# Reordered last batch and a per-row-tile, hand-scheduled epilogue for the GNN residual-norm kernel

A Trainium2 kernel in raw Bass, reviewed for correctness before it was run.

## The reference

~~~python
import numpy as np
import jax
import jax.numpy as jnp
def _softmax(x, axis=-1):
    return jax.nn.softmax(x, axis=axis)
def _gelu(x):
    return jax.nn.gelu(x, approximate=True)
def _silu(x):
    return jax.nn.silu(x)
def _sigmoid(x):
    return jax.nn.sigmoid(x)
def _layernorm(x, axis=-1, eps=1e-05):
    m = jnp.mean(x, axis=axis, keepdims=True)
    v = jnp.var(x, axis=axis, keepdims=True)
    return (x - m) / jnp.sqrt(v + eps)
def _scatter_add(tgt, idx, src, axis=0):
    return tgt.at[idx].add(src)
def _segment_sum(src, seg, n):
    return jax.ops.segment_sum(src, seg, n)
kernel_name = 'mk_adj_resnorm_d1_adj_r2_c05e53'
def setup_inputs(seed: int=0):
    np.random.seed(seed)
    _w = jnp.asarray
    def _rec_inputs():
        import jax
        import jax.numpy as jnp
        _gk = jax.random.key(seed)
        x = -0.0004039 + 1 * jax.random.normal(jax.random.fold_in(_gk, 1), (32, 256, 384), jnp.float32)
        _a = jax.random.bernoulli(jax.random.fold_in(_gk, 2), 0.03125, (32, 256, 256))
        _af = _a.astype(jnp.float32)
        adj = _af
        return (x, adj)
    x, adj = _rec_inputs()
    def _L0_gnn_setup():
        import jax, jax.numpy as jnp
        import numpy as np
        B, L, H = (8, 1024, 384)
        LN_EPS = 1e-12
        key = jax.random.key(seed)
        ks = jax.random.split(key, 10)
        hidden_state = jax.random.normal(ks[0], (B, L, H), dtype=jnp.float32)
        adjacency = jax.random.randint(ks[1], (B, L, L), 0, 2).astype(jnp.float32)
        bound = 1.0 / np.sqrt(H)
        W_left = jax.random.normal(ks[2], (H, H), dtype=jnp.float32) * np.sqrt(2.0 / (H + H))
        b_left = jax.random.uniform(ks[3], (H,), minval=-bound, maxval=bound, dtype=jnp.float32)
        W_self = jax.random.normal(ks[4], (H, H), dtype=jnp.float32) * np.sqrt(2.0 / (H + H))
        b_self = jax.random.uniform(ks[5], (H,), minval=-bound, maxval=bound, dtype=jnp.float32)
        W_right = jax.random.normal(ks[6], (H, H), dtype=jnp.float32) * np.sqrt(2.0 / (H + H))
        b_right = jax.random.uniform(ks[7], (H,), minval=-bound, maxval=bound, dtype=jnp.float32)
        gamma = jnp.ones((H,), dtype=jnp.float32)
        beta = jnp.zeros((H,), dtype=jnp.float32)
        return {'hidden_state': hidden_state, 'adjacency': adjacency, 'W_left': W_left, 'b_left': b_left, 'W_self': W_self, 'b_self': b_self, 'W_right': W_right, 'b_right': b_right, 'gamma': gamma, 'beta': beta}
    _L0_gnn_all = _L0_gnn_setup()
    _L0_gnn_in = {k: v for k, v in _L0_gnn_all.items() if k in ('W_left', 'b_left', 'W_self', 'b_self', 'W_right', 'b_right', 'gamma', 'beta')}
    del _L0_gnn_all
    return {'x': x, 'adj': adj, 'L0_gnn_W_left': _L0_gnn_in['W_left'], 'L0_gnn_b_left': _L0_gnn_in['b_left'], 'L0_gnn_W_self': _L0_gnn_in['W_self'], 'L0_gnn_b_self': _L0_gnn_in['b_self'], 'L0_gnn_W_right': _L0_gnn_in['W_right'], 'L0_gnn_b_right': _L0_gnn_in['b_right'], 'L0_gnn_gamma': _L0_gnn_in['gamma'], 'L0_gnn_beta': _L0_gnn_in['beta']}
def reference(x, adj, L0_gnn_W_left, L0_gnn_b_left, L0_gnn_W_self, L0_gnn_b_self, L0_gnn_W_right, L0_gnn_b_right, L0_gnn_gamma, L0_gnn_beta):
    import jax
    import jax.numpy as jnp
    def _L0_gnn_ref(hidden_state, adjacency, W_left, b_left, W_self, b_self, W_right, b_right, gamma, beta):
        import jax, jax.numpy as jnp
        import numpy as np
        B, L, H = (8, 1024, 384)
        LN_EPS = 1e-12
        h = hidden_state
        d = h.shape[-1]
        n = h.shape[1]
        u = jnp.einsum('bld,bmd->blm', h, h) / jnp.sqrt(jnp.asarray(d, h.dtype))
        p = jax.nn.softmax(u, axis=-1)
        delta = p * adjacency
        attn = delta / (jnp.sum(delta, axis=2, keepdims=True) + 1e-10)
        h_left = jnp.einsum('bld,ed->ble', h, W_left) + b_left
        h_self = jnp.einsum('bld,ed->ble', h, W_self) + b_self
        h_right = jnp.einsum('bld,ed->ble', h, W_right) + b_right
        i = jnp.arange(n)[:, None]
        j = jnp.arange(n)[None, :]
        attn_left = jnp.where(j > i, attn, 0.0)
        attn_right = jnp.where(j < i, attn, 0.0)
        diag_a = jnp.diagonal(attn, axis1=1, axis2=2)
        ctx = jnp.einsum('blm,bmd->bld', attn_left, h_left) + diag_a[..., None] * h_self + jnp.einsum('blm,bmd->bld', attn_right, h_right)
        mu = jnp.mean(ctx, axis=-1, keepdims=True)
        var = jnp.mean(jnp.square(ctx - mu), axis=-1, keepdims=True)
        o = (ctx - mu) / jnp.sqrt(var + LN_EPS) * gamma + beta
        return jax.nn.relu(o)
    x = _layernorm(x + _L0_gnn_ref(x, adj, L0_gnn_W_left, L0_gnn_b_left, L0_gnn_W_self, L0_gnn_b_self, L0_gnn_W_right, L0_gnn_b_right, L0_gnn_gamma, L0_gnn_beta), axis=-1)
    return x
_drawn_inputs = setup_inputs
def setup_inputs(seed=0):
    import zlib
    import numpy as np
    out = dict(_drawn_inputs(seed))
    spreads = {'L0_gnn_gamma': (1.0, 0.2), 'L0_gnn_beta': (0.0, 0.1)}
    factors = {'L0_gnn_b_self': 8.0}
    for name, (base, spread) in spreads.items():
        noise = np.random.default_rng([zlib.crc32(name.encode()), seed]).standard_normal(out[name].shape)
        drawn = base * np.exp(spread * noise) if base else spread * noise
        out[name] = jnp.asarray(drawn.astype(out[name].dtype))
    for name, factor in factors.items():
        out[name] = (out[name] * factor).astype(out[name].dtype)
    return out
~~~

## The kernel before

This version passed the check below.

~~~python
from contextlib import ExitStack
import concourse.bass as bass
from concourse import mybir
P = 128
UNROLL = 4
F32 = mybir.dt.float32
F32R = mybir.dt.float32r
ALU = mybir.AluOpType
ACT = mybir.ActivationFunctionType
AX = mybir.AxisListType.X
LN1_EPS = 1e-12
LN2_EPS = 1e-5
SUM_EPS = 1e-10
class Batch:
    def __init__(self, turn, u):
        self.turn, self.u = turn, u
        self.b = UNROLL * turn + u if isinstance(turn, int) else None
    def plus(self, d):
        return Batch(self.turn, self.u + d)
    def exists(self, batches):
        return self.b is None or 0 <= self.b < batches
    def n(self, per, c=0):
        return self.turn * (UNROLL * per) + (self.u * per + c)
    def slot(self, ring):
        return self.u % ring
    def loads(self, ring, c=0):
        return self.turn * (16 * UNROLL // ring) + 16 * (self.u // ring + c)
def every_batch(eng, batches, one):
    turns = batches // UNROLL
    for u in range(UNROLL):
        one(Batch(0, u))
    with eng.Fori(1, turns - 1) as turn:
        for u in range(UNROLL):
            one(Batch(turn, u))
    for u in range(UNROLL):
        one(Batch(turns - 1, u))
def gnn_resnorm(nc, x, x_t, adj, wt_left, b_left, wt_self, b_self, wt_right, b_right, gamma, beta, out):
    BATCHES, L, H = x.shape
    T = L // P
    C = H // P
    assert T == 2 and C == 3 and BATCHES % UNROLL == 0
    SCALE = 1.0 / float(H) ** 0.5
    LEFT, RIGHT, SELF = range(3)
    WARM_UP = 16
    GROUPS = [(LEFT, 0), (RIGHT, 0), (LEFT, 1), (RIGHT, 1), (SELF, 0), (SELF, 1)]
    NG, NSPLIT, PBANKS = 6, 4, 4
    BANK = 512
    ONE = H
    HE = H + 2
    R = 32
    Q = P // R
    FULL, MASK_LEFT, MASK_RIGHT = range(3)
    ATTEND = [
        [(MASK_LEFT, 0, 0), (MASK_RIGHT, 0, 1), (FULL, 1, 2)],
        [(FULL, 2, 1), (MASK_LEFT, 1, 2), (MASK_RIGHT, 1, 3)],
    ]
    with ExitStack() as ctx:
        def sb(name, shape, dt=F32):
            return ctx.enter_context(nc.sbuf_tensor(name, shape, dt))
        def psum(name, shape):
            return ctx.enter_context(nc.psum_tensor(name, shape, F32))
        def sem(name):
            return ctx.enter_context(nc.semaphore(name))
        ident = sb("ident", [P, P])
        zeros = sb("zeros", [P, HE], F32R)
        minus_half = sb("minus_half", [P, 2 * T])
        w_raw = [sb(f"w_raw{w}", [P, C, H]) for w in range(3)]
        w_hi = [sb(f"w_hi{w}", [P, C, H], F32R) for w in range(3)]
        w_lo = [sb(f"w_lo{w}", [P, C, H], F32R) for w in range(3)]
        bias = [sb(f"bias{w}", [P, HE]) for w in range(3)]
        gamma_sb = sb("gamma_sb", [P, H])
        beta_sb = sb("beta_sb", [P, H])
        x_sb = [sb(f"x_sb{i}", [P, T, H]) for i in range(UNROLL)]
        xt_sb = [sb(f"xt_sb{i}", [P, C, L]) for i in range(UNROLL)]
        adj_sb = [sb(f"adj_sb{i}", [P, T, L]) for i in range(UNROLL)]
        xt_hi = [sb(f"xt_hi{i}", [P, C, L], F32R) for i in range(UNROLL)]
        xt_lo = [sb(f"xt_lo{i}", [P, C, L], F32R) for i in range(UNROLL)]
        z_sum = [sb(f"z_sum{i}", [P, T]) for i in range(2)]
        diag = [sb(f"diag{i}", [P, T]) for i in range(2)]
        y_sb = [sb(f"y_sb{i}", [P, T, H]) for i in range(2)]
        out_sb = [sb(f"out_sb{i}", [P, T, H]) for i in range(2)]
        row_max = sb("row_max", [P, T])
        neg_max = sb("neg_max", [P, T])
        delta = sb("delta", [P, T, L])
        on_diag = sb("on_diag", [P, T, P])
        turned = sb("turned", [P, Q * T * T * R])
        dt_raw = sb("dt_raw", [P, Q, T * T, R])
        dt_full = sb("dt_full", [P, 2, T * T, P], F32R)
        dt_left = sb("dt_left", [P, 2, T, P], F32R)
        dt_right = sb("dt_right", [P, 2, T, P], F32R)
        proj_hi = sb("proj_hi", [P, NSPLIT, HE], F32R)
        proj_lo = sb("proj_lo", [P, NSPLIT, HE], F32R)
        stats1 = sb("stats1", [P, T, 6])
        stats2 = sb("stats2", [P, T, 6])
        moments = sb("moments", [P, 2 * T, 2])
        denom = sb("denom", [P, T])
        eps = sb("eps", [P, 2 * T])
        var_eps = sb("var_eps", [P, 2 * T])
        rstd = [sb(f"rstd{i}", [P, 2 * T]) for i in range(2)]
        shift = [sb(f"shift{i}", [P, 2 * T]) for i in range(2)]
        normed = sb("normed", [P, T, H])
        scaled = sb("scaled", [P, T, H])
        shifted = sb("shifted", [P, T, H])
        ps_scores = psum("ps_scores", [P, T, L])
        ps_warm = psum("ps_warm", [P, P])
        ps_proj = [psum(f"ps_proj{i}", [P, BANK]) for i in range(PBANKS)]
        ps_ctx = psum("ps_ctx", [P, T, BANK])
        x_loaded = [sem(f"x_loaded{i}") for i in range(UNROLL)]
        xt_loaded = [sem(f"xt_loaded{i}") for i in range(UNROLL)]
        adj_loaded = [sem(f"adj_loaded{i}") for i in range(UNROLL)]
        w_loaded = [sem(f"w_loaded{w}") for w in range(3)]
        biases_loaded = sem("biases_loaded")
        vectors_loaded = sem("vectors_loaded")
        stored = [sem(f"stored{i}") for i in range(2)]
        ident_zeroed = sem("ident_zeroed")
        ident_ready = sem("ident_ready")
        minus_half_ready = sem("minus_half_ready")
        zeros_ready = sem("zeros_ready")
        ones_ready = sem("ones_ready")
        moments_ready = sem("moments_ready")
        w_hi_ready = sem("w_hi_ready")
        w_lo_ready = [sem(f"w_lo_ready{w}") for w in range(3)]
        banks_opened = sem("banks_opened")
        scores_ready = sem("scores_ready")
        turned_ready = sem("turned_ready")
        turned_stored = sem("turned_stored")
        dt_loaded = sem("dt_loaded")
        proj_ready = sem("proj_ready")
        ctx_ready = sem("ctx_ready")
        xt_hi_ready = sem("xt_hi_ready")
        neg_max_ready = sem("neg_max_ready")
        exp_ready = sem("exp_ready")
        dt_hi_ready = sem("dt_hi_ready")
        proj_hi_ready = sem("proj_hi_ready")
        proj_seeded = sem("proj_seeded")
        ctx_seeded = sem("ctx_seeded")
        normed_ready = sem("normed_ready")
        out_ready = sem("out_ready")
        xt_lo_ready = sem("xt_lo_ready")
        row_max_ready = sem("row_max_ready")
        delta_ready = sem("delta_ready")
        diag_ready = sem("diag_ready")
        dt_lo_ready = sem("dt_lo_ready")
        proj_lo_ready = sem("proj_lo_ready")
        stats1_ready = sem("stats1_ready")
        moments1_ready = sem("moments1_ready")
        denom_ready = sem("denom_ready")
        eps_ready = sem("eps_ready")
        var_eps_ready = sem("var_eps_ready")
        shift_ready = sem("shift_ready")
        y_ready = sem("y_ready")
        stats2_ready = sem("stats2_ready")
        moments2_ready = sem("moments2_ready")
        triangles_ready = sem("triangles_ready")
        rstd_ready = sem("rstd_ready")
        scaled_ready = [sem(f"scaled_ready{t}") for t in range(T)]
        shifted_ready = [sem(f"shifted_ready{t}") for t in range(T)]
        x_rows = x.rearrange("b (t p) h -> b p t h", p=P)
        xt_rows = x_t.rearrange("b (c p) l -> b p c l", p=P)
        adj_rows = adj.rearrange("b (t p) m -> b p t m", p=P)
        out_rows = out.rearrange("b (t p) h -> b p t h", p=P)
        def bank(at, g):
            assert UNROLL * NG % PBANKS == 0
            return (at.u * NG + g) % PBANKS
        dt_dram = nc.dram_tensor("dt_dram", [P, Q * T * T * R], F32, kind="Internal")
        dt_rows = dt_dram.rearrange("(a c) (q e) -> q c a e", c=R, q=Q)
        block = ctx.enter_context(nc.Block())
        @block.sync
        def _(sp):
            def load(b, slot):
                sp.dma_start(xt_sb[slot][:], xt_rows[b]).then_inc(xt_loaded[slot], 16)
                sp.dma_start(x_sb[slot][:], x_rows[b]).then_inc(x_loaded[slot], 16)
                sp.dma_start(adj_sb[slot][:], adj_rows[b]).then_inc(adj_loaded[slot], 16)
            def turn(at):
                sp.wait_ge(turned_ready, at.n(1, 1))
                sp.dma_start(dt_dram[:], turned[:]).then_inc(turned_stored, 16)
                sp.wait_ge(turned_stored, at.n(16, 16))
                for q in range(Q):
                    sp.dma_start(dt_raw[q * R:(q + 1) * R].rearrange("p a k r -> p a (k r)"), dt_rows[q]).then_inc(dt_loaded, 16)
            sp.dma_start(xt_sb[0][:], xt_rows[0]).then_inc(xt_loaded[0], 16)
            biases = (b_left, b_right, b_self)
            for w, wt in ((LEFT, wt_left), (RIGHT, wt_right), (SELF, wt_self)):
                sp.dma_start(w_raw[w][:], wt.rearrange("(c p) e -> p c e", p=P)).then_inc(w_loaded[w], 16)
                if w == LEFT:
                    for v in range(3):
                        sp.dma_start(bias[v][:, 0:H], biases[v].partition_broadcast(P)).then_inc(biases_loaded, 16)
                    sp.dma_start(adj_sb[0][:], adj_rows[0]).then_inc(adj_loaded[0], 16)
                    sp.dma_start(xt_sb[1][:], xt_rows[1]).then_inc(xt_loaded[1], 16)
            for to, vector in ((gamma_sb, gamma), (beta_sb, beta)):
                sp.dma_start(to[:], vector.partition_broadcast(P)).then_inc(vectors_loaded, 16)
            sp.dma_start(adj_sb[1][:], adj_rows[1]).then_inc(adj_loaded[1], 16)
            for b in range(2):
                sp.dma_start(x_sb[b][:], x_rows[b]).then_inc(x_loaded[b], 16)
            turn(Batch(0, 0))
            for b in range(2, UNROLL):
                load(b, b)
            def store(at):
                sp.wait_ge(out_ready, at.n(T, T))
                sp.dma_start(out_rows[at.n(1)], out_sb[at.slot(2)][:]).then_inc(stored[at.slot(2)], 16)
            def one(at):
                ahead, behind, nxt = at.plus(2), at.plus(-2), at.plus(1)
                if behind.exists(BATCHES):
                    if ahead.exists(BATCHES):
                        sp.wait_ge(y_ready, behind.n(T, T))
                        load(ahead.n(1), ahead.slot(UNROLL))
                if nxt.exists(BATCHES):
                    turn(nxt)
                if behind.exists(BATCHES):
                    store(behind)
            every_batch(sp, BATCHES, one)
            end = Batch(BATCHES // UNROLL, 0)
            store(end.plus(-2))
            store(end.plus(-1))
            for s in stored:
                sp.wait_ge(s, 16 * (BATCHES // 2))
        @block.tensor
        def _(pe):
            def product(to, pairs, seeded):
                passes = [(s[i], m[j]) for s, m in pairs for i, j in ((0, 0), (0, 1), (1, 0))]
                for k, (stationary, moving) in enumerate(passes):
                    mm = nc.tensor.matmul(to, stationary, moving, start=(k == 0 and not seeded),
                                          stop=(k == len(passes) - 1), skip_group_check=seeded)
                return mm
            def xt(at, c, a, b):
                par = at.slot(UNROLL)
                return xt_hi[par][:, c, a:b], xt_lo[par][:, c, a:b]
            def scores(at):
                pe.wait_ge(xt_lo_ready, at.n(1, 1))
                if at.b != 0:
                    pe.wait_ge(delta_ready, at.n(1, 0))
                for t in range(T):
                    mm = product(ps_scores[:, t, :], [(xt(at, c, t * P, (t + 1) * P), xt(at, c, 0, L)) for c in range(C)], False)
                mm.then_inc(scores_ready, 1)
            def project(at, g):
                w, t = GROUPS[g]
                if at.b == 0 and t == 0:
                    pe.wait_ge(w_lo_ready[w], 1)
                pe.wait_ge(proj_seeded, at.n(NG, g + 1))
                product(ps_proj[bank(at, g)][:, 0:H],
                        [(xt(at, c, t * P, (t + 1) * P), (w_hi[w][:, c, :], w_lo[w][:, c, :])) for c in range(C)],
                        True).then_inc(proj_ready, 1)
            def attend(at, t):
                if t == 0:
                    pe.wait_ge(triangles_ready, at.n(2 * T, 2 * T))
                pe.wait_ge(ctx_seeded, at.n(T, t + 1))
                from_ = (dt_full, dt_left, dt_right)
                for which, blk, g in ATTEND[t]:
                    pe.wait_ge(proj_lo_ready, at.n(NSPLIT, g + 1))
                    hi, lo = (from_[which][:, half, blk, :] for half in range(2))
                    m_hi, m_lo = proj_hi[:, g, :], proj_lo[:, g, :]
                    for s, m in ((hi, m_hi), (hi, m_lo), (lo, m_hi)):
                        mm = nc.tensor.matmul(ps_ctx[:, t, 0:HE], s, m, start=False, stop=True, skip_group_check=True)
                mm.then_inc(ctx_ready, 1)
            pe.wait_ge(zeros_ready, 1)
            for to in (*(p[:, 0:HE] for p in ps_proj), *(ps_ctx[:, t, 0:HE] for t in range(T))):
                mm = nc.tensor.matmul(to, zeros[:, 0:P], zeros[:], start=True, stop=True)
            mm.then_inc(banks_opened, 1)
            pe.wait_ge(ident_ready, 1)
            for _ in range(WARM_UP):
                nc.tensor.transpose(ps_warm[:], ident[:], ident[:])
            first = Batch(0, 0)
            scores(first)
            def one(at):
                nxt = at.plus(1)
                project(at, 0)
                project(at, 1)
                if nxt.exists(BATCHES):
                    scores(nxt)
                for g in range(2, NG):
                    project(at, g)
                for t in range(T):
                    attend(at, t)
            every_batch(pe, BATCHES, one)
        @block.scalar
        def _(act):
            def split_xt(at):
                act.wait_ge(xt_loaded[at.slot(UNROLL)], at.loads(UNROLL, 1))
                nc.scalar.activation(xt_hi[at.slot(UNROLL)][:], xt_sb[at.slot(UNROLL)][:], ACT.Copy).then_inc(xt_hi_ready, 1)
            def exps(at):
                act.wait_ge(row_max_ready, at.n(1, 1))
                nc.scalar.activation(neg_max[:], row_max[:], ACT.Copy, scale=-SCALE).then_inc(neg_max_ready, 1)
                act.wait_ge(neg_max_ready, at.n(1, 1))
                for t in range(T):
                    nc.scalar.activation(ps_scores[:, t, :], ps_scores[:, t, :], ACT.Exp, bias=neg_max[:, t:t + 1],
                                         scale=SCALE, accum_out=z_sum[at.slot(2)][:, t:t + 1]).then_inc(exp_ready, 1)
            def seed_proj(at, g):
                w, _ = GROUPS[g]
                if g >= PBANKS:
                    act.wait_ge(proj_lo_ready, at.n(NSPLIT, g - PBANKS + 1))
                elif at.b != 0 and g + 2 < NSPLIT:
                    act.wait_ge(proj_lo_ready, at.n(NSPLIT, g + 2 + 1 - NSPLIT))
                elif at.b != 0:
                    act.wait_ge(ctx_seeded, at.n(T, g + 2 + 1 - NSPLIT - T))
                to = HE if w == SELF else H
                nc.scalar.activation(ps_proj[bank(at, g)][:, 0:to], bias[w][:, 0:to], ACT.Copy).then_inc(proj_seeded, 1)
            def split_proj(at, g):
                act.wait_ge(proj_ready, at.n(NG, g + 1))
                nc.scalar.activation(proj_hi[:, g, 0:H], ps_proj[bank(at, g)][:, 0:H], ACT.Copy).then_inc(proj_hi_ready, 1)
            def split_delta(at):
                act.wait_ge(dt_loaded, at.n(64, 64))
                nc.scalar.activation(dt_full[:, 0, :, :].rearrange("p k (a r) -> p k a r", a=Q),
                                     dt_raw[:].rearrange("p a k r -> p k a r"), ACT.Copy).then_inc(dt_hi_ready, 1)
            def seed_ctx(at, t):
                act.wait_ge(proj_ready, at.n(NG, NSPLIT + t + 1))
                if t == 0:
                    act.wait_ge(diag_ready, at.n(T, T))
                nc.scalar.activation(ps_ctx[:, t, 0:HE], ps_proj[bank(at, NSPLIT + t)][:, 0:HE], ACT.Copy,
                                     scale=diag[at.slot(2)][:, t:t + 1]).then_inc(ctx_seeded, 1)
            def normalise(at):
                act.wait_ge(shift_ready, at.n(1, 1))
                for t in range(T):
                    nc.scalar.activation(normed[:, t, :], ps_ctx[:, t, 0:H], ACT.Identity, bias=shift[at.slot(2)][:, t:t + 1],
                                         scale=rstd[at.slot(2)][:, t:t + 1]).then_inc(normed_ready, 1)
            def outputs(at):
                nxt = at.plus(1).slot(2)
                act.wait_ge(shift_ready, at.n(1, 2))
                if at.plus(-2).exists(BATCHES):
                    act.wait_ge(stored[at.slot(2)], at.loads(2, 0))
                for t in range(T):
                    nc.scalar.activation(out_sb[at.slot(2)][:, t, :], y_sb[at.slot(2)][:, t, :], ACT.Identity,
                                         bias=shift[nxt][:, T + t:T + t + 1], scale=rstd[nxt][:, T + t:T + t + 1]
                                         ).then_inc(out_ready, 1)
            first = Batch(0, 0)
            split_xt(first)
            act.wait_ge(banks_opened, 1)
            act.wait_ge(ones_ready, 1)
            act.wait_ge(w_loaded[LEFT], 16)
            nc.scalar.activation(w_hi[LEFT][:], w_raw[LEFT][:], ACT.Copy).then_inc(w_hi_ready, 1)
            act.wait_ge(biases_loaded, 3 * 16)
            for g in range(PBANKS):
                seed_proj(first, g)
            for w in (RIGHT, SELF):
                act.wait_ge(w_loaded[w], 16)
                nc.scalar.activation(w_hi[w][:], w_raw[w][:], ACT.Copy).then_inc(w_hi_ready, 1)
            exps(first)
            split_xt(first.plus(1))
            def one(at):
                nxt = at.plus(1)
                before, second, ahead = at.plus(-1), at.plus(-2), at.plus(2)
                split_proj(at, 0)
                split_delta(at)
                if before.exists(BATCHES):
                    normalise(before)
                split_proj(at, 1)
                seed_proj(at, 4)
                seed_proj(at, 5)
                if nxt.exists(BATCHES):
                    exps(nxt)
                split_proj(at, 2)
                split_proj(at, 3)
                if nxt.exists(BATCHES):
                    seed_proj(nxt, 0)
                seed_ctx(at, 0)
                if nxt.exists(BATCHES):
                    seed_proj(nxt, 1)
                if ahead.exists(BATCHES):
                    split_xt(ahead)
                seed_ctx(at, 1)
                if nxt.exists(BATCHES):
                    seed_proj(nxt, 2)
                if second.exists(BATCHES):
                    outputs(second)
                if nxt.exists(BATCHES):
                    seed_proj(nxt, 3)
            every_batch(act, BATCHES, one)
            end = Batch(BATCHES // UNROLL, 0)
            normalise(end.plus(-1))
            outputs(end.plus(-2))
            outputs(end.plus(-1))
        @block.vector
        def _(dve):
            def split_xt(at):
                dve.wait_ge(xt_hi_ready, at.n(1, 1))
                nc.vector.tensor_tensor(xt_lo[at.slot(UNROLL)][:], xt_sb[at.slot(UNROLL)][:],
                                        xt_hi[at.slot(UNROLL)][:].bitcast(F32), ALU.subtract).then_inc(xt_lo_ready, 1)
            def maxima(at):
                dve.wait_ge(scores_ready, at.n(1, 1))
                nc.vector.reduce_max(row_max[:], ps_scores[:], AX).then_inc(row_max_ready, 1)
            def deltas(at):
                dve.wait_ge(adj_loaded[at.slot(UNROLL)], at.loads(UNROLL, 1))
                dve.wait_ge(exp_ready, at.n(T, T))
                nc.vector.tensor_tensor(delta[:], ps_scores[:], adj_sb[at.slot(UNROLL)][:], ALU.mult).then_inc(delta_ready, 1)
            def turn(at):
                dve.wait_ge(delta_ready, at.n(1, 1))
                if at.b != 0:
                    dve.wait_ge(turned_stored, at.n(16, 0))
                nc.vector.transpose(turned[:].rearrange("p (q k r) -> p k q r", q=Q, k=T * T),
                                    delta[:].rearrange("p t (h q c) -> p (t h) q c", q=Q, c=R)).then_inc(turned_ready, 1)
            def diagonal(at):
                dve.wait_ge(delta_ready, at.n(1, 1))
                for t in range(T):
                    nc.vector.scalar_tensor_tensor(on_diag[:, t, :], delta[:, t, t * P:(t + 1) * P], 1.0, ident[:],
                                                   ALU.mult, ALU.mult, accum_out=diag[at.slot(2)][:, t:t + 1]
                                                   ).then_inc(diag_ready, 1)
            def split_proj(at, g):
                dve.wait_ge(proj_hi_ready, at.n(NSPLIT, g + 1))
                nc.vector.tensor_tensor(proj_lo[:, g, 0:H], ps_proj[bank(at, g)][:, 0:H],
                                        proj_hi[:, g, 0:H].bitcast(F32), ALU.subtract).then_inc(proj_lo_ready, 1)
            def split_delta(at):
                dve.wait_ge(dt_hi_ready, at.n(1, 1))
                lo, hi = (dt_full[:, half, :, :].rearrange("p k (a r) -> p k a r", a=Q) for half in (1, 0))
                nc.vector.tensor_tensor(lo, dt_raw[:].rearrange("p a k r -> p k a r"), hi.bitcast(F32),
                                        ALU.subtract).then_inc(dt_lo_ready, 1)
            def context_stats(at, t):
                dve.wait_ge(ctx_ready, at.n(T, t + 1))
                nc.vector.bn_stats(stats1[:, t, :], ps_ctx[:, t, 0:H]).then_inc(stats1_ready, 1)
            def norm_variances(at):
                dve.wait_ge(stats1_ready, at.n(T, T))
                nc.vector.scalar_tensor_tensor(denom[:], z_sum[at.slot(2)][:], SUM_EPS, ps_ctx[:, :, ONE], ALU.mult, ALU.add
                                               ).then_inc(denom_ready, 1)
                for t in range(T):
                    nc.vector.bn_aggr(moments[:, t, :], stats1[:, t, :]).then_inc(moments1_ready, 1)
                dve.wait_ge(denom_ready, at.n(1, 1))
                nc.vector.scalar_tensor_tensor(eps[:, 0:T], denom[:], LN1_EPS, denom[:], ALU.mult, ALU.mult
                                               ).then_inc(eps_ready, 1)
            def norm_var_eps(at, moments1, moments2):
                dve.wait_ge(moments1_ready, moments1)
                if moments2 is not None:
                    dve.wait_ge(moments2_ready, moments2)
                dve.wait_ge(eps_ready, moments1_eps(at))
                nc.vector.tensor_tensor(var_eps[:], moments[:, :, 1], eps[:], ALU.add).then_inc(var_eps_ready, 1)
            def moments1_eps(at):
                return at.n(1, 1)
            def norm_shift(at):
                dve.wait_ge(rstd_ready, at.n(1, 1))
                nc.vector.scalar_tensor_tensor(shift[at.slot(2)][:], moments[:, :, 0], -1.0, rstd[at.slot(2)][:], ALU.mult, ALU.mult
                                               ).then_inc(shift_ready, 1)
            def residual(at, t):
                dve.wait_ge(shifted_ready[t], at.n(1, 1))
                if t == 0:
                    dve.wait_ge(x_loaded[at.slot(UNROLL)], at.loads(UNROLL, 1))
                nc.vector.scalar_tensor_tensor(y_sb[at.slot(2)][:, t, :], shifted[:, t, :], 0.0, x_sb[at.slot(UNROLL)][:, t, :],
                                               ALU.max, ALU.add).then_inc(y_ready, 1)
            def residual_stats(at, t):
                dve.wait_ge(y_ready, at.n(T, t + 1))
                nc.vector.bn_stats(stats2[:, t, :], y_sb[at.slot(2)][:, t, :]).then_inc(stats2_ready, 1)
            def residual_moments(at):
                for t in range(T):
                    nc.vector.bn_aggr(moments[:, T + t, :], stats2[:, t, :]).then_inc(moments2_ready, 1)
            def split_weight(w):
                dve.wait_ge(w_hi_ready, w + 1)
                nc.vector.tensor_tensor(w_lo[w][:], w_raw[w][:], w_hi[w][:].bitcast(F32), ALU.subtract
                                        ).then_inc(w_lo_ready[w], 1)
            nc.vector.memset(zeros[:].bitcast(F32), 0.0).then_inc(zeros_ready, 1)
            nc.vector.memset(bias[SELF][:, ONE:ONE + 1], 1.0)
            nc.vector.memset(bias[SELF][:, ONE + 1:HE], 0.0).then_inc(ones_ready, 1)
            nc.vector.memset(proj_hi[:, :, ONE:ONE + 1].bitcast(F32), 1.0)
            nc.vector.memset(proj_hi[:, :, ONE + 1:HE].bitcast(F32), 0.0)
            nc.vector.memset(proj_lo[:, :, ONE:HE].bitcast(F32), 0.0)
            nc.vector.memset(eps[:], LN2_EPS)
            nc.vector.memset(moments[:], 1.0).then_inc(moments_ready, 1)
            first = Batch(0, 0)
            split_xt(first)
            split_weight(LEFT)
            split_weight(RIGHT)
            maxima(first)
            dve.wait_ge(moments_ready, 1)
            deltas(first)
            turn(first)
            dve.wait_ge(ident_ready, 1)
            diagonal(first)
            split_xt(first.plus(1))
            def one(at):
                before, second = at.plus(-1), at.plus(-2)
                nxt, ahead = at.plus(1), at.plus(2)
                if before.exists(BATCHES):
                    context_stats(before, 1)
                    norm_variances(before)
                    norm_var_eps(before, before.n(T, T), second.n(T, T) if second.exists(BATCHES) else None)
                split_proj(at, 0)
                if before.exists(BATCHES):
                    norm_shift(before)
                split_delta(at)
                split_proj(at, 1)
                if nxt.exists(BATCHES):
                    maxima(nxt)
                if before.exists(BATCHES):
                    residual(before, 0)
                    residual_stats(before, 0)
                if nxt.exists(BATCHES):
                    deltas(nxt)
                    turn(nxt)
                split_proj(at, 2)
                split_proj(at, 3)
                if nxt.exists(BATCHES):
                    diagonal(nxt)
                if before.exists(BATCHES):
                    residual(before, 1)
                    residual_stats(before, 1)
                if ahead.exists(BATCHES):
                    split_xt(ahead)
                if before.exists(BATCHES):
                    dve.wait_ge(stats2_ready, before.n(T, T))
                context_stats(at, 0)
                if before.exists(BATCHES):
                    residual_moments(before)
            every_batch(dve, BATCHES, one)
            end = Batch(BATCHES // UNROLL, 0)
            before, second = end.plus(-1), end.plus(-2)
            context_stats(before, 1)
            norm_variances(before)
            norm_var_eps(before, before.n(T, T), second.n(T, T))
            norm_shift(before)
            for t in range(T):
                residual(before, t)
                residual_stats(before, t)
            dve.wait_ge(stats2_ready, before.n(T, T))
            residual_moments(before)
            dve.wait_ge(moments2_ready, before.n(T, T))
            nc.vector.tensor_tensor(var_eps[:], moments[:, :, 1], eps[:], ALU.add).then_inc(var_eps_ready, 1)
            norm_shift(end)
        @block.gpsimd
        def _(pool):
            nc.gpsimd.memset(ident[:], 0.0).then_inc(ident_zeroed, 1)
            nc.gpsimd.memset(minus_half[:], -0.5).then_inc(minus_half_ready, 1)
            pool.wait_ge(ident_zeroed, 1)
            nc.gpsimd.affine_select(out=ident[:], in_=ident[:], compare_op=ALU.not_equal, fill=1.0, base=0,
                                    pattern=[[-1, P]], channel_multiplier=1).then_inc(ident_ready, 1)
            pool.wait_ge(minus_half_ready, 1)
            pool.wait_ge(w_hi_ready, SELF + 1)
            nc.gpsimd.tensor_tensor(w_lo[SELF][:], w_raw[SELF][:], w_hi[SELF][:].bitcast(F32), ALU.subtract
                                    ).then_inc(w_lo_ready[SELF], 1)
            pool.wait_ge(vectors_loaded, 2 * 16)
            def triangles(at):
                for t in range(T):
                    for to, sign in ((dt_left, 1), (dt_right, -1)):
                        nc.gpsimd.affine_select(out=to[:, :, t, :], in_=dt_full[:, :, (T + 1) * t, :].bitcast(F32), compare_op=ALU.is_gt,
                                                fill=0.0, base=0, pattern=[[0, 2], [-sign, P]], channel_multiplier=sign
                                                ).then_inc(triangles_ready, 1)
            def power(at):
                pool.wait_ge(var_eps_ready, at.n(1, 1))
                nc.gpsimd.tensor_tensor(rstd[at.slot(2)][:], var_eps[:], minus_half[:], ALU.pow).then_inc(rstd_ready, 1)
            def gamma_of(at, t):
                pool.wait_ge(normed_ready, at.n(T, t + 1))
                nc.gpsimd.tensor_tensor(scaled[:, t, :], normed[:, t, :], gamma_sb[:], ALU.mult).then_inc(scaled_ready[t], 1)
            def beta_of(at, t):
                pool.wait_ge(scaled_ready[t], at.n(1, 1))
                nc.gpsimd.tensor_tensor(shifted[:, t, :], scaled[:, t, :], beta_sb[:], ALU.add).then_inc(shifted_ready[t], 1)
            def one(at):
                before = at.plus(-1)
                if before.exists(BATCHES):
                    power(before)
                    gamma_of(before, 0)
                    beta_of(before, 0)
                pool.wait_ge(dt_lo_ready, at.n(1, 1))
                if before.exists(BATCHES):
                    gamma_of(before, 1)
                triangles(at)
                if before.exists(BATCHES):
                    beta_of(before, 1)
            every_batch(pool, BATCHES, one)
            end = Batch(BATCHES // UNROLL, 0)
            power(end.plus(-1))
            for t in range(T):
                gamma_of(end.plus(-1), t)
                beta_of(end.plus(-1), t)
            pool.wait_ge(out_ready, end.plus(-2).n(T, T))
            power(end)
_INS = ["x", "x_t", "adj", "L0_gnn_W_left", "L0_gnn_b_left", "L0_gnn_W_self", "L0_gnn_b_self", "L0_gnn_W_right",
        "L0_gnn_b_right", "L0_gnn_gamma", "L0_gnn_beta"]
def kernel(**inputs):
    import numpy as _np
    import concourse.bacc as _bacc
    from concourse import mybir as _mybir
    from concourse.bass_utils import run_bass_kernel_spmd as _run
    nc = _bacc.Bacc("TRN2", target_bir_lowering=False, num_devices=1)
    arrays, args = {}, []
    for name in _INS:
        a = _np.asarray(inputs["x" if name == "x_t" else name])
        a = _np.ascontiguousarray(a.swapaxes(-1, -2) if "_W_" in name or name == "x_t" else a)
        arrays[f"in_{name}"] = a
        args.append(nc.dram_tensor(f"in_{name}", a.shape, _mybir.dt.from_np(a.dtype), kind="ExternalInput").ap())
    shape = arrays["in_x"].shape
    out = nc.dram_tensor("out_dram", shape, _mybir.dt.float32, kind="ExternalOutput").ap()
    gnn_resnorm(nc, *args, out)
    r = _run(nc, [arrays], core_ids=[0])
    return r.results[0]["out_dram"]
~~~

## The change

The change shortens the serial tail after the last of the 32 batches. In that batch the tensor engine projects the first SELF tile before the second RIGHT tile, so context tile 0 can be attended, measured and normalised while the remaining projections still run. The epilogue then handles the two row tiles separately. VectorE takes over the gamma and beta work, GpSimd supplies single-column inverse roots, the final output tile is split between ScalarE and VectorE, and each row tile is stored as soon as it is ready.

~~~diff
--- before.py
+++ after.py
@@ -43,8 +43,9 @@
     LEFT, RIGHT, SELF = range(3)
     WARM_UP = 16
     GROUPS = [(LEFT, 0), (RIGHT, 0), (LEFT, 1), (RIGHT, 1), (SELF, 0), (SELF, 1)]
     NG, NSPLIT, PBANKS = 6, 4, 4
+    LAST_ORDER = [0, 1, 2, 4, 3, 5]
     BANK = 512
     ONE = H
     HE = H + 2
     R = 32
@@ -149,8 +150,17 @@
         var_eps_ready = sem("var_eps_ready")
         shift_ready = sem("shift_ready")
         y_ready = sem("y_ready")
         stats2_ready = sem("stats2_ready")
+        last_denom_ready = sem("last_denom_ready")
+        last_moments_ready = sem("last_moments_ready")
+        last_eps_ready = sem("last_eps_ready")
+        last_scaled_ready = sem("last_scaled_ready")
+        last_shifted_ready = sem("last_shifted_ready")
+        last_var_ready = sem("last_var_ready")
+        last_rstd_ready = sem("last_rstd_ready")
+        last_shift_ready = sem("last_shift_ready")
+        last_half_ready = sem("last_half_ready")
         moments2_ready = sem("moments2_ready")
         triangles_ready = sem("triangles_ready")
         rstd_ready = sem("rstd_ready")
         scaled_ready = [sem(f"scaled_ready{t}") for t in range(T)]
@@ -163,8 +173,12 @@
             assert UNROLL * NG % PBANKS == 0
             return (at.u * NG + g) % PBANKS
         dt_dram = nc.dram_tensor("dt_dram", [P, Q * T * T * R], F32, kind="Internal")
         dt_rows = dt_dram.rearrange("(a c) (q e) -> q c a e", c=R, q=Q)
+        def last(at):
+            return at.b == BATCHES - 1
+        def order(at):
+            return LAST_ORDER if last(at) else list(range(NG))
         block = ctx.enter_context(nc.Block())
         @block.sync
         def _(sp):
             def load(b, slot):
@@ -209,11 +223,16 @@
                     store(behind)
             every_batch(sp, BATCHES, one)
             end = Batch(BATCHES // UNROLL, 0)
             store(end.plus(-2))
-            store(end.plus(-1))
-            for s in stored:
-                sp.wait_ge(s, 16 * (BATCHES // 2))
+            final = end.plus(-1)
+            for t in range(T):
+                sp.wait_ge(out_ready, final.n(T, t + 1))
+                if t == T - 1:
+                    sp.wait_ge(last_half_ready, 1)
+                sp.dma_start(out_rows[BATCHES - 1][:, t, :], out_sb[final.slot(2)][:, t, :]).then_inc(stored[final.slot(2)], 16)
+            for i in range(2):
+                sp.wait_ge(stored[i], 16 * (BATCHES // 2 + (T - 1 if i == final.slot(2) else 0)))
         @block.tensor
         def _(pe):
             def product(to, pairs, seeded):
                 passes = [(s[i], m[j]) for s, m in pairs for i, j in ((0, 0), (0, 1), (1, 0))]
@@ -261,16 +280,17 @@
             first = Batch(0, 0)
             scores(first)
             def one(at):
                 nxt = at.plus(1)
-                project(at, 0)
-                project(at, 1)
-                if nxt.exists(BATCHES):
-                    scores(nxt)
-                for g in range(2, NG):
+                for i, g in enumerate(order(at)):
                     project(at, g)
-                for t in range(T):
-                    attend(at, t)
+                    if i == 1 and nxt.exists(BATCHES):
+                        scores(nxt)
+                    if i == 3 and last(at):
+                        attend(at, 0)
+                if not last(at):
+                    attend(at, 0)
+                attend(at, 1)
             every_batch(pe, BATCHES, one)
         @block.scalar
         def _(act):
             def split_xt(at):
@@ -293,16 +313,16 @@
                     act.wait_ge(ctx_seeded, at.n(T, g + 2 + 1 - NSPLIT - T))
                 to = HE if w == SELF else H
                 nc.scalar.activation(ps_proj[bank(at, g)][:, 0:to], bias[w][:, 0:to], ACT.Copy).then_inc(proj_seeded, 1)
             def split_proj(at, g):
-                act.wait_ge(proj_ready, at.n(NG, g + 1))
+                act.wait_ge(proj_ready, at.n(NG, order(at).index(g) + 1))
                 nc.scalar.activation(proj_hi[:, g, 0:H], ps_proj[bank(at, g)][:, 0:H], ACT.Copy).then_inc(proj_hi_ready, 1)
             def split_delta(at):
                 act.wait_ge(dt_loaded, at.n(64, 64))
                 nc.scalar.activation(dt_full[:, 0, :, :].rearrange("p k (a r) -> p k a r", a=Q),
                                      dt_raw[:].rearrange("p a k r -> p k a r"), ACT.Copy).then_inc(dt_hi_ready, 1)
             def seed_ctx(at, t):
-                act.wait_ge(proj_ready, at.n(NG, NSPLIT + t + 1))
+                act.wait_ge(proj_ready, at.n(NG, order(at).index(NSPLIT + t) + 1))
                 if t == 0:
                     act.wait_ge(diag_ready, at.n(T, T))
                 nc.scalar.activation(ps_ctx[:, t, 0:HE], ps_proj[bank(at, NSPLIT + t)][:, 0:HE], ACT.Copy,
                                      scale=diag[at.slot(2)][:, t:t + 1]).then_inc(ctx_seeded, 1)
@@ -346,28 +366,38 @@
                 seed_proj(at, 5)
                 if nxt.exists(BATCHES):
                     exps(nxt)
                 split_proj(at, 2)
+                if last(at):
+                    outputs(second)
+                    seed_ctx(at, 0)
                 split_proj(at, 3)
                 if nxt.exists(BATCHES):
                     seed_proj(nxt, 0)
-                seed_ctx(at, 0)
+                if not last(at):
+                    seed_ctx(at, 0)
                 if nxt.exists(BATCHES):
                     seed_proj(nxt, 1)
                 if ahead.exists(BATCHES):
                     split_xt(ahead)
                 seed_ctx(at, 1)
                 if nxt.exists(BATCHES):
                     seed_proj(nxt, 2)
-                if second.exists(BATCHES):
+                if second.exists(BATCHES) and not last(at):
                     outputs(second)
                 if nxt.exists(BATCHES):
                     seed_proj(nxt, 3)
             every_batch(act, BATCHES, one)
             end = Batch(BATCHES // UNROLL, 0)
-            normalise(end.plus(-1))
             outputs(end.plus(-2))
-            outputs(end.plus(-1))
+            final = end.plus(-1)
+            y, to = y_sb[final.slot(2)], out_sb[final.slot(2)]
+            rs, sh = rstd[end.slot(2)], shift[end.slot(2)]
+            act.wait_ge(stored[final.slot(2)], final.loads(2, 0))
+            for t, h in ((0, 0), (1, H // 2)):
+                act.wait_ge(last_shift_ready, t + 1)
+                nc.scalar.activation(to[:, t, h:H], y[:, t, h:H], ACT.Identity, bias=sh[:, T + t:T + t + 1],
+                                     scale=rs[:, T + t:T + t + 1]).then_inc(out_ready, 1)
         @block.vector
         def _(dve):
             def split_xt(at):
                 dve.wait_ge(xt_hi_ready, at.n(1, 1))
@@ -480,9 +510,10 @@
                 if nxt.exists(BATCHES):
                     deltas(nxt)
                     turn(nxt)
                 split_proj(at, 2)
-                split_proj(at, 3)
+                if not last(at):
+                    split_proj(at, 3)
                 if nxt.exists(BATCHES):
                     diagonal(nxt)
                 if before.exists(BATCHES):
                     residual(before, 1)
@@ -495,21 +526,65 @@
                 if before.exists(BATCHES):
                     residual_moments(before)
             every_batch(dve, BATCHES, one)
             end = Batch(BATCHES // UNROLL, 0)
-            before, second = end.plus(-1), end.plus(-2)
-            context_stats(before, 1)
-            norm_variances(before)
-            norm_var_eps(before, before.n(T, T), second.n(T, T))
-            norm_shift(before)
-            for t in range(T):
-                residual(before, t)
-                residual_stats(before, t)
-            dve.wait_ge(stats2_ready, before.n(T, T))
-            residual_moments(before)
-            dve.wait_ge(moments2_ready, before.n(T, T))
+            final, second = end.plus(-1), end.plus(-2)
+            own, nxt = final.slot(2), end.slot(2)
+            def last_variance(t):
+                dve.wait_ge(stats1_ready, final.n(T, t + 1))
+                nc.vector.scalar_tensor_tensor(denom[:, t:t + 1], z_sum[own][:, t:t + 1], SUM_EPS, ps_ctx[:, t, ONE:ONE + 1],
+                                               ALU.mult, ALU.add).then_inc(last_denom_ready, 1)
+                nc.vector.bn_aggr(moments[:, t, :], stats1[:, t, :]).then_inc(last_moments_ready, 1)
+                dve.wait_ge(last_denom_ready, t + 1)
+                nc.vector.scalar_tensor_tensor(eps[:, t:t + 1], denom[:, t:t + 1], LN1_EPS, denom[:, t:t + 1], ALU.mult, ALU.mult
+                                               ).then_inc(last_eps_ready, 1)
+                dve.wait_ge(last_moments_ready, t + 1)
+                dve.wait_ge(last_eps_ready, t + 1)
+            def last_centre(t):
+                nc.vector.scalar_tensor_tensor(scaled[:, t, :], ps_ctx[:, t, 0:H], moments[:, t, 0:1], gamma_sb[:],
+                                               ALU.subtract, ALU.mult).then_inc(last_scaled_ready, 1)
+            def last_residual(t):
+                dve.wait_ge(last_scaled_ready, t + 1)
+                nc.vector.scalar_tensor_tensor(shifted[:, t, :], scaled[:, t, :], rstd[own][:, t:t + 1], beta_sb[:],
+                                               ALU.mult, ALU.add).then_inc(last_shifted_ready, 1)
+                dve.wait_ge(last_shifted_ready, t + 1)
+                nc.vector.scalar_tensor_tensor(y_sb[own][:, t, :], shifted[:, t, :], 0.0, x_sb[final.slot(UNROLL)][:, t, :],
+                                               ALU.max, ALU.add).then_inc(y_ready, 1)
+                residual_stats(final, t)
+                dve.wait_ge(stats2_ready, final.n(T, t + 1))
+                nc.vector.bn_aggr(moments[:, T + t, :], stats2[:, t, :]).then_inc(moments2_ready, 1)
+                dve.wait_ge(moments2_ready, final.n(T, t + 1))
+                last_var_eps(T + t)
+            def last_var_eps(k):
+                nc.vector.tensor_tensor(var_eps[:, k:k + 1], moments[:, k, 1:2], eps[:, k:k + 1], ALU.add).then_inc(last_var_ready, 1)
+            def last_shift(t):
+                k = T + t
+                nc.vector.scalar_tensor_tensor(shift[nxt][:, k:k + 1], moments[:, k, 0:1], -1.0, rstd[nxt][:, k:k + 1],
+                                               ALU.mult, ALU.mult).then_inc(last_shift_ready, 1)
+            last_variance(0)
+            dve.wait_ge(moments2_ready, second.n(T, T))
             nc.vector.tensor_tensor(var_eps[:], moments[:, :, 1], eps[:], ALU.add).then_inc(var_eps_ready, 1)
-            norm_shift(end)
+            dve.wait_ge(vectors_loaded, 2 * 16)
+            last_centre(0)
+            split_proj(final, 3)
+            norm_shift(final)
+            dve.wait_ge(x_loaded[final.slot(UNROLL)], final.loads(UNROLL, 1))
+            dve.wait_ge(out_ready, final.n(T, -T))
+            last_residual(0)
+            context_stats(final, 1)
+            last_variance(1)
+            last_var_eps(1)
+            last_centre(1)
+            dve.wait_ge(last_rstd_ready, 1)
+            last_shift(0)
+            dve.wait_ge(last_rstd_ready, 2)
+            last_residual(1)
+            dve.wait_ge(last_rstd_ready, 3)
+            last_shift(1)
+            dve.wait_ge(stored[own], final.loads(2, 0))
+            dve.wait_ge(last_shift_ready, 2)
+            nc.vector.tensor_scalar(out_sb[own][:, 1, 0:H // 2], y_sb[own][:, 1, 0:H // 2], rstd[nxt][:, T + 1:T + 2],
+                                    shift[nxt][:, T + 1:T + 2], ALU.mult, ALU.add).then_inc(last_half_ready, 1)
         @block.gpsimd
         def _(pool):
             nc.gpsimd.memset(ident[:], 0.0).then_inc(ident_zeroed, 1)
             nc.gpsimd.memset(minus_half[:], -0.5).then_inc(minus_half_ready, 1)
@@ -550,13 +625,11 @@
                     beta_of(before, 1)
             every_batch(pool, BATCHES, one)
             end = Batch(BATCHES // UNROLL, 0)
             power(end.plus(-1))
-            for t in range(T):
-                gamma_of(end.plus(-1), t)
-                beta_of(end.plus(-1), t)
-            pool.wait_ge(out_ready, end.plus(-2).n(T, T))
-            power(end)
+            for i, (to, k) in enumerate(((rstd[0], T), (rstd[1], 1), (rstd[0], T + 1))):
+                pool.wait_ge(last_var_ready, i + 1)
+                nc.gpsimd.tensor_tensor(to[:, k:k + 1], var_eps[:, k:k + 1], minus_half[:, k:k + 1], ALU.pow).then_inc(last_rstd_ready, 1)
 _INS = ["x", "x_t", "adj", "L0_gnn_W_left", "L0_gnn_b_left", "L0_gnn_W_self", "L0_gnn_b_self", "L0_gnn_W_right",
         "L0_gnn_b_right", "L0_gnn_gamma", "L0_gnn_beta"]
 def kernel(**inputs):
     import numpy as _np
~~~

## The check

The check is the build for the chip, then a run in the instruction-level simulator with its race detector on. The run must end, and the outputs must be finite and agree with the reference within bounds. The ways it can end:

A. it passes
B. a data race: two accesses to the same memory (SBUF, PSUM or DRAM) that nothing orders, a PSUM bank conflict among them
C. a semaphore race: a wait that different increments can meet, or an increment or clear that is not ordered with a wait and can change what the wait sees
D. deadlock or hang: instructions wait on each other for ever, whether the build finds the cycle, the simulator stops, or the run times out
E. NaN or inf turns up in an output or on the way
F. wrong values: finite, but they differ from the reference by more than the check allows
G. a read of memory that was never written or still holds another tile's data, or an access out of bounds
H. the build refuses the kernel: no space, an operand or instruction that the hardware rules do not allow, or a check of the builder such as low-precision accumulation
I. the chip stops the program with an error

## The review, before the run

Numbers used: BATCHES = 32, so `final` is `Batch(8,-1)` with b = 31, `slot(2)` = 1, `slot(UNROLL)` = 3, `n(T,c)` = 62+c and `loads(2,0)` = 240. `end.slot(2)` is 0. Inside the `Fori`, `at.b` is None, so `last(at)` is false and the steady state is unchanged.

**Reordered batch 31.** PE runs groups 0,1,2,4, then `attend(31,0)`, then 3,5, then `attend(31,1)`.
- `order(at).index(g)+1` gives `proj_ready` offsets 1,2,3,5 for the splits and 4,6 for `seed_ctx`. These match PE's order.
- Banks are (18+g)%4: group 4 reuses bank 2 after the split of group 0, and group 3 stays alone in bank 1. `bank(final,3)` = (-6+3)%4 = 1, the same bank.
- `attend(31,0)` needs `proj_lo_ready` 127 (splits 0–2), `triangles_ready` 128 and `ctx_seeded` 63. None depends on group 3.
- ACT reaches `seed_ctx(31,0)` after `outputs(29)`, which needs `shift_ready` 31 and `stored[1]` 224 (`store(27)`, issued in SP's trip 29). There is no cycle.
- VectorE omits split 3 in the trip and does it in the tail. `context_stats(31,0)` precedes it and needs only `attend(31,0)`. Split 3 then releases `attend(31,1)`, which comes before the `ctx_ready` 64 wait.

**Early full-width `var_eps`.** Column 1 still holds batch 30's variance and eps, which are finite. `power(final)` therefore leaves a stale `rstd[1][:,1]`. Pool's second tail step rewrites it, and `last_residual(1)` waits for `last_rstd_ready` 2. Columns T and T+1 belong to batch 30, as `outputs(30)` expects, guarded by `moments2_ready` 62.

**Reuse of buffers.**
- `y_sb[1]`, `rstd[0][:,T:]` and `shift[0][:,T:]` are read by `outputs(29)`. `dve.wait_ge(out_ready, final.n(T, -T))` is 60, exactly the end of that call. Pool's writes follow through `last_var_ready`.
- `scaled` and `shifted` were last used by Pool for batch 30. VectorE took `shifted_ready` in `residual(30,t)`.
- `moments[:,T+t]` is rewritten after `norm_shift(final)` read it. Waits on later VectorE results stand between the two.
- `outputs(30)` reads columns 2–3 of `rstd[1]` while Pool writes column 1, so the bytes are disjoint.
- `out_sb[1]`: ACT and VectorE both wait for `stored[1]` ≥ 240 (`store(29)`) and write disjoint halves of tile 1.

**Same-engine read-after-write.** The Trainium skill's VectorE page says program order alone does not make this safe. Every new pair has a wait: denom→eps, moments/eps→var_eps, scaled→shifted→y→stats2→moments, and shift→final `tensor_scalar`.

**Counts.** `last_var_ready` rises for columns 2, 1, 3, which is Pool's list order. `out_ready` ends at 64. `stored[1]` ends at 16·17 = 272 and `stored[0]` at 256, as SP waits. `x_loaded[3]` is 128. SP also waits for `last_half_ready` before storing tile 1.

**PSUM.** VectorE's tile 0 work touches only context bank 0, while ACT and PE use context bank 1 and projection banks. Each new `scalar_tensor_tensor` has at most one PSUM tensor input, within the limit on the skill's PSUM page.

**Numerics.** (ctx−mean)·gamma·rstd+beta is the same formula regrouped. eps = 1e-12·denom² is unchanged. Rows without neighbours give zero times a finite rstd.

**Least trusted place.** `dve.wait_ge(stored[own], final.loads(2, 0))` can run while the tile 0 store is raising the same semaphore from 240 to 256. The skill's DMA page warns about two in-flight DMAs sharing a semaphore. Here that store is issued only after `out_ready` 63, and ACT produces 63 only after its own wait for 240. The first 240 can therefore come only from earlier stores. The tile 0 and tile 1 stores may overlap, but only their full total is waited for.

**Build.** The new operands are fp32. A pointer scalar in `scalar_tensor_tensor` and positional `tensor_scalar` look ordinary.

Chances: A 0.84, B 0.04, C 0.04, D 0.02, E 0.01, F 0.02, G 0.01, H 0.02, I 0.00.

Forecast: A

## The result

The version passed the check. It also gave the right result on a Trainium2 chip.

## An earlier try

An earlier version of this change failed with a data race:

~~~text
RaceCondition: Single-core race (core 0)
WRITE(y_sb1) without proper synchronization with prior op READ(y_sb1) which is Activation instruction #668, but this WRITE is only synchronized with Activation instructions through #666.
Prior Instruction I-2360 : ACT Activation wait:S[stored1]>=224 out=[dt.float32@out_sb1_set:[[768, 128], [1, 384]]] in=[dt.float32@y_sb1_set:[[768, 128], [1, 384]], dt.float32@shift0_set+2:[[4, 128], [1, 1]], dt.float32@rstd0_set+2:[[4, 128], [1, 1]], 0] func=ActivationFunctionType.Identity  update:S[out_ready]++1
Current Instruction I-3079 : DVE TensorScalarPtr wait:S[last_shifted_ready]>=1 out=[dt.float32@y_sb1_set:[[768, 128], [1, 384]]] in=[dt.float32@shifted_set:[[768, 128], [1, 384]], 0, dt.float32@x_sb3_set:[[768, 128], [1, 384]]] op0=AluOpType.max reverse0=False op1=AluOpType.add reverse1=False apply_transpose=False is_tensor_scalar_addr=False is_scalar_tensor_tensor=True is_tensor_tensor_scan=False negate_second_output=False  update:S[y_ready]++1
  Fil
~~~

From that version to this one:

~~~diff
--- before.py
+++ after.py
@@ -368,6 +368,7 @@
                     exps(nxt)
                 split_proj(at, 2)
                 if last(at):
+                    outputs(second)
                     seed_ctx(at, 0)
                 split_proj(at, 3)
                 if nxt.exists(BATCHES):
@@ -381,7 +382,7 @@
                 seed_ctx(at, 1)
                 if nxt.exists(BATCHES):
                     seed_proj(nxt, 2)
-                if second.exists(BATCHES):
+                if second.exists(BATCHES) and not last(at):
                     outputs(second)
                 if nxt.exists(BATCHES):
                     seed_proj(nxt, 3)
@@ -567,6 +568,7 @@
             split_proj(final, 3)
             norm_shift(final)
             dve.wait_ge(x_loaded[final.slot(UNROLL)], final.loads(UNROLL, 1))
+            dve.wait_ge(out_ready, final.n(T, -T))
             last_residual(0)
             context_stats(final, 1)
             last_variance(1)
~~~

## Which parts matter

Each of these was run through the same check:

- the change without its part at lines 484 to 558 (from `split_proj(at, 3)`) of the kernel before: deadlocked ("DeadlockException: Deadlock detected! / simulate(): machine quiescent with 11 timeline(s) still parked — deadlock: /   core 0 I-2368: parked on SemWait { wait: SyncWait { sync_type: semaphore, id: 166, ant_name: Some("last_shift_ready"), wait_mode: sem_ge_imm, wait_value: Some(1), wait_reg: None }, receive_overhead_ns: 8 }")

## Why

**`y_sb[1]`, where the earlier try failed.** The two instructions in that message can be counted out.
- The ACT read names `out_sb1`, `y_sb1`, `shift0` and `rstd0` at column 2, and waits for `stored1` ≥ 224. That is 14 odd-batch stores, so it is `outputs(29)`, tile 0.
- The VectorE write takes `shifted` and `x_sb3` into `y_sb1`, so it is `last_residual(0)` for batch 31.

In that try `outputs(second)` still stood after `seed_ctx(at, 1)`. The last ACT signal VectorE had taken was `split_proj(final, 3)`'s wait on `proj_hi_ready`, and ACT raises that before `seed_ctx(at, 1)`. This agrees with "only synchronized with Activation instructions through #666".

The final version adds `dve.wait_ge(out_ready, final.n(T, -T))`, which is 60: two increments for each of batches 0 to 29. The same wait covers `shift[0]` columns 2 and 3. It also covers `rstd[0]` there, because Pool's tail rewrites those columns after `last_var_ready`, which VectorE raises later.

The version also moves `outputs(second)` ahead of `seed_ctx(at, 0)` and split 3. ACT then raises `proj_hi_ready` 128 after the reads, so the move alone may order them too. The two edits were not run apart. By the code, the wait alone would close no cycle.

**The new order on PE and ACT.** PE runs `attend(at, 0)` after groups 0, 1, 2, 4 and before group 3.
- `ATTEND[0]` uses groups 0, 1 and 2 only.
- `seed_ctx` waits on `order(at).index(NSPLIT + t) + 1`, which is `proj_ready` 190 for tile 0.
- With the old `NSPLIT + t + 1` it would wait for 191, raised by group 3. PE issues group 3 after `attend(at, 0)`, which waits for `ctx_seeded` 63 from that same `seed_ctx`, so the two would deadlock (not run).
- Leaving ACT's `split_proj(at, 3)` ahead of `seed_ctx(at, 0)` would close the same cycle (not run).

On VectorE, `split_proj(final, 3)` stands before `context_stats(final, 1)`. PE's `attend(at, 1)` needs the former and feeds the latter.

**Columns shared with Pool.** VectorE raises `last_var_ready` for columns 2, 1, 3. Pool's list `(rstd[0], T), (rstd[1], 1), (rstd[0], T + 1)` follows that order. Another order would let Pool read a column not yet renewed (not run). The full-width `var_eps` leaves batch 30's column 1 in place. Pool rewrites `rstd[1]` column 1, and `last_residual(1)` waits for `last_rstd_ready` 2.

**Output halves.** ACT and VectorE write disjoint halves of `out_sb[1]` tile 1. SP waits for `out_ready` 64 and for `last_half_ready` before that store. VectorE's wait for `stored[1]` ≥ 240 cannot be filled by the tile 0 store. SP issues that store after `out_ready` 63, which ACT raises only after its own wait for 240. The final count is 15 + 2 stores, or 272, as SP waits.

**New readers.** VectorE now reads `gamma_sb` and `beta_sb` itself, and `dve.wait_ge(vectors_loaded, 2 * 16)` guards them.

**The run with a part left out.** Lines 484 to 558 hold both the VectorE tail and Pool's tail. With the old ones back, ACT's tail still executes `act.wait_ge(last_shift_ready, t + 1)`. The only increment of that semaphore is in the omitted `last_shift`, so the wait has no producer. The run shows that the new ACT tail cannot finish with the old VectorE and Pool tails. It tests none of the finer orders above.

**Not settled.** The earlier try lacked the wait and the move together; no single wait was removed by itself and run. The two messages print one race and one parked wait; what else would have been reported is not shown.

## On a chip

A simulator pass leaves open whether the chip's own timing, for instance of the two tile stores that share `stored[1]`, meets an interleaving the simulator did not. Here the result says the version was also right on a Trainium2 chip, but nothing shown tells which interleavings that run met. This rests on the code and the printed result.

## The review in hindsight

The forecast was right. The step closest to the earlier failure was "`dve.wait_ge(out_ready, final.n(T, -T))` is 60, exactly the end of that call", tied to `outputs(29)` as the reader of `y_sb[1]`, `rstd[0]` and `shift[0]`. The earlier try lacked that line, and the move of `outputs(second)`, and raced on that call's read of `y_sb[1]`.

The `proj_ready` offsets worked out through `order(at).index(g)+1` also mattered, since the old offsets would have closed a cycle.

The ranking did not point at the earlier failure. The least trust went to `dve.wait_ge(stored[own], final.loads(2, 0))`, which the review then closed soundly. The place that had really failed, the reuse of `y_sb[1]` behind a late ACT reader, got one bullet. The review also did not note that moving `outputs(second)` ahead of split 3 may give a second order for the same reads.

## What to carry to other kernels

When work moves to another engine in a kernel's tail, list every earlier reader of each double-buffered tile it now overwrites, and find the semaphore that the new writer takes after the last of those reads. A signal from the same reading engine helps only if it fires once the read has completed: the earlier try waited on one that came before. When the new tail replaces semaphores, change producer and consumer together; the run with the VectorE and Pool tails left out stopped on a wait that nothing raises.
